# A change to a kernel

A Trainium2 kernel in raw Bass. Each change is traced through the code before it is run; then its result is given, and at the end why.

## The inputs

From the reference program:

~~~python
kernel_name = 'mk_adj_preln_d4_adj_r2_ff6ac5'
~~~

The reference program's inputs, by name, type and shape:

~~~text
x: float32 [8, 1024, 128]
adj: int32 [1024, 1024]
L0_gnn_Wq: float32 [128, 128]
L0_gnn_bq: float32 [128]
L0_gnn_Wk: float32 [128, 128]
L0_gnn_bk: float32 [128]
L0_gnn_Wv: float32 [128, 128]
L0_gnn_bv: float32 [128]
L0_gnn_Wo: float32 [128, 128]
L0_gnn_bo: float32 [128]
L0_gnn_gamma: float32 [128]
L0_gnn_beta: float32 [128]
L1_gnn_W: float32 [128, 128]
L1_gnn_a: float32 [256, 1]
L2_gnn_W: float32 [128, 128]
L2_gnn_a: float32 [256, 1]
L3_gnn_mlp1_w: float32 [128, 256]
L3_gnn_mlp1_b: float32 [256]
L3_gnn_mlp2_w: float32 [256, 128]
L3_gnn_mlp2_b: float32 [128]
L3_gnn_W_fc: float32 [256, 256]
L3_gnn_a_fc: float32 [512, 1]
L3_gnn_W_hand: float32 [128, 128]
L3_gnn_a_hand: float32 [256, 1]
~~~

## The kernel

This version passes the check below. Parts that the changes do not touch are left out, as marked.

~~~python
import math
from contextlib import ExitStack
import concourse.bass as bass
from concourse import mybir
F32 = mybir.dt.float32
F32R = mybir.dt.float32r
BF16 = mybir.dt.bfloat16
I32 = mybir.dt.int32
ALU = mybir.AluOpType
ACT = mybir.ActivationFunctionType
AX_X = mybir.AxisListType.X
P = 128
# ... lines 13 to 16 left out
def nth(b, per, k):
    return b * per + k
# ... lines 19 to 37 left out
def pipelined(eng, batches, step, lead):
    looped = batches - lead
    assert looped % 2 == 0 and looped >= 2
    with eng.Fori(0, looped // 2) as pair:
        for s in (0, 1):
            step(pair * 2 + s, s, pair, lead)
    for b in range(looped, batches):
        step(b, b % 2, b // 2, batches - 1 - b)
def masks_phase(nc, adj, clip_high, edge_bias, ident, NT, N):
    with ExitStack() as ctx:
        ph = Phase(nc, ctx, "high" if clip_high is not None else "bias")
# ... lines 49 to 95 left out
                for c in range(NT):
                    dve.wait_ge(turn_done, c + 1)
                    dve.tensor_scalar(clip_high[:, c, :], turned[:, c % 2, 0:N], CLIP_HI - CLIP_LO, CLIP_LO, ALU.mult,
                                      ALU.add).then_inc(high_made, 1)
class Norm:
    def __init__(self, ph, NT, F, buffers=2):
        self.ph, self.NT, self.F = ph, NT, F
        self.x = ph.sb("ln_x", [P, buffers, NT, F])
        self.stats = ph.sb("ln_stats", [P, NT, 6])
        self.mv = ph.sb("ln_mean_var", [P, NT, 2])
        self.var_eps = ph.sb("ln_var_eps", [P, NT])
        self.rstd = ph.sb("ln_rstd", [P, NT])
        self.minus_half = ph.sb("ln_minus_half", [P, NT])
        self.nmr = ph.sb("ln_minus_mean_rstd", [P, NT])
        self.y = ph.sb("ln_y", [P, NT, F])
        self.x_here = [ph.sem(f"x_here{i}") for i in range(buffers)]
        self.stats_made = ph.sem("ln_stats_made")
        self.mv_made = ph.sem("ln_mv_made")
        self.eps_added = ph.sem("ln_eps_added")
        self.rstd_made = ph.sem("ln_rstd_made")
        self.const_made = ph.sem("ln_const_made")
        self.nmr_made = ph.sem("ln_nmr_made")
        self.y_made = ph.sem("ln_y_made")
    def vector(self, dve, b, s, turn):
        self.statistics(dve, b, s, turn)
        self.scale(dve, b, s)
    def statistics(self, dve, b, s, turn):
        NT = self.NT
        dve.wait_ge(self.x_here[s], nth(turn, 16, 16))
        for t in range(NT):
            dve.bn_stats(self.stats[:, t, :], self.x[:, s, t, :]).then_inc(self.stats_made, 1)
        self.ph.wait_apart(dve, self.stats_made, nth(b, NT, NT))
        for t in range(NT):
            dve.bn_aggr(self.mv[:, t, :], self.stats[:, t, :]).then_inc(self.mv_made, 1)
        dve.wait_ge(self.mv_made, nth(b, NT, NT))
        dve.tensor_scalar(self.var_eps[:], self.mv[:, :, 1], LN_EPS, None, ALU.add).then_inc(self.eps_added, 1)
    def scale(self, dve, b, s):
        NT = self.NT
        dve.wait_ge(self.rstd_made, nth(b, 1, 1))
        for t in range(NT):
            dve.tensor_scalar(self.y[:, t, :], self.x[:, s, t, :], self.mv[:, t, 0:1], self.rstd[:, t:t + 1],
                              ALU.subtract, ALU.mult).then_inc(self.y_made, 1)
    def minus_mean(self, dve, b):
# ... lines 139 to 144 stand in the diff
    def gpsimd(self, pool, b):
        pool.wait_ge(self.eps_added, nth(b, 1, 1))
        pool.tensor_tensor(self.rstd[:], self.var_eps[:], self.minus_half[:], ALU.pow).then_inc(self.rstd_made, 1)
def gat_phase(nc, tag, B, N, F, edge_bias, ident, W, a, x_in, x_out, kind, resid=None, hT_in=None):
    NT = N // P
    HB = NT // 2
    FE = F + 1
    normed = kind != "hand"
    TB = NT
    with ExitStack() as ctx:
        ph = Phase(nc, ctx, tag)
        wa = ph.sb("wa", [P, FE + P])
        w_in = ph.sb("w_in", [P, F])
        wT = ph.sb("wT", [P, F])
        a_in = ph.sb("a_in", [F, 2])
        wa2 = ph.sb("wa2", [P, 1])
        ln = Norm(ph, NT, F, buffers=1)
        x = ph.sb("x", [P, 2, NT, F])
        x_here = [ph.sem("x_again0"), ph.sem("x_again1")]
        if not normed:
            rs = ph.sb("rs", [P, 2, NT, F])
            rs_here = [ph.sem("rs_here0"), ph.sem("rs_here1")]
            hT_here = ph.sem("hT_here")
        hT = ph.sb("hT", [P, N])
        H = ph.sb("H", [P, 2, NT, FE])
        s2row = ph.sb("s2row", [P, N])
        s2row4 = ph.sb("s2row4", [P, N])
        y = ph.sb("y", [P, NT, N])
        u = ph.sb("u", [P, NT])
        s1m4 = ph.sb("s1m4", [P, NT])
        z = ph.sb("z", [P, NT])
        mx = ph.sb("mx", [P, NT])
        shift = ph.sb("shift", [P, NT])
        t_buf = ph.sb("t_buf", [P, TB, N])
        pr = ph.sb("pr", [P, NT, N])
        den = ph.sb("den", [P, 2, NT])
        rden = ph.sb("rden", [P, NT])
        prT = ph.sb("prT", [P, 2, NT, P])
        v = ph.sb("v", [P, 2, HB, F])
        vneg = ph.sb("vneg", [P, 2, HB, F])
        vexp = ph.sb("vexp", [P, 2, HB, F])
        res = ph.sb("res", [P, 2, HB, F])
        minus1 = ph.sb("minus1", [P, 1])
        minus1_made = ph.sem("minus1_made")
        work = ph.ps("work", [P, 2, 512])
        turned = ph.ps("turned", [P, 2, N])
        acc = ph.ps("acc", [P, 2, HB, F])
        w_here = ph.sem("w_here")
        w_turned = ph.sem("w_turned")
        wT_made = ph.sem("wT_made")
        wa_done = ph.sem("wa_done")
        wa_copied = ph.sem("wa_copied")
        wext_made = ph.sem("wext_made")
        work_full = ph.sem("work_full")
        hT_made = ph.sem("hT_made")
        s2_made = ph.sem("s2_made")
        H_made = ph.sem("H_made")
        y_max = ph.sem("y_max")
        s1m4_made = ph.sem("s1m4_made")
        z_made = ph.sem("z_made")
        mx_made = ph.sem("mx_made")
        shift_made = ph.sem("shift_made")
        t_made = ph.sem("t_made")
        pr_made = ph.sem("pr_made")
        turn_done = ph.sem("turn_done")
        prT_made = ph.sem("prT_made")
        weighed = ph.sem("weighed")
        rden_made = ph.sem("rden_made")
        v_made = ph.sem("v_made")
        vneg_made = ph.sem("vneg_made")
        vexp_made = ph.sem("vexp_made")
        vexp2_made = ph.sem("vexp2_made")
        sum_made = ph.sem("sum_made")
        sum2_made = ph.sem("sum2_made")
        res_made = ph.sem("res_made")
        stored = [ph.sem("stored0"), ph.sem("stored1")]
        block = ctx.enter_context(nc.Block())
        JOBS = 5 if normed else 4
        H_JOBS = [(0, 3), (3, 3), (6, 2)]
# ... lines 224 to 230 stand in the diff
            for k in range(2):
                sp.dma_start(a_in[:, k:k + 1], a[k * F:(k + 1) * F, :]).then_inc(w_here, 16)
            def load(b, s):
                sp.dma_start(x[:, s, :, :], rows(x_in, b)).then_inc(x_here[s], 16)
                if not normed:
                    sp.dma_start(rs[:, s, :, :], rows(resid, b)).then_inc(rs_here[s], 16)
            def load_input(b):
                first = isinstance(b, int) and b == 0
                if normed:
                    if not first:
                        ph.wait_apart(sp, ln.y_made, nth(b, NT, 0))
                    sp.dma_start(ln.x[:, 0, :, :], rows(x_in, b)).then_inc(ln.x_here[0], 16)
                else:
                    if not first:
                        ph.wait_apart(sp, work_full, nth(b, JOBS, 0))
                    sp.dma_start(hT[:], hT_in[b]).then_inc(hT_here, 16)
            load_input(0)
            load(0, 0)
            load_input(1)
# ... lines 250 to 259 stand in the diff
            pipelined(sp, B, step, 4)
            for k in range(2):
                sp.wait_ge(stored[k], 16 * B + 16)
        @block.gpsimd
        def _(pool):
            pool.sem_inc(weighed, 2)
            pool.sem_inc(prT_made, 2)
            pool.sem_inc(v_made, NT)
            pool.sem_inc(rden_made, 1)
            for k in range(2):
                pool.sem_inc(stored[k], 16)
            if kind == "hand":
                pool.memset(minus1[:], -1.0).then_inc(minus1_made, 1)
            if normed:
# ... lines 274 to 283 stand in the diff
            dve.wait_ge(w_turned, 1)
            dve.tensor_copy(wT[:], work[:, 0, 0:F]).then_inc(wT_made, 1)
            dve.tensor_copy(wa[:, 0:F], w_in[:]).then_inc(wext_made, 1)
            dve.wait_ge(wa_done, 1)
            dve.tensor_copy(wa2[:], work[:, 1, 1:2]).then_inc(wa_copied, 1)
            dve.tensor_copy(wa[:, F:FE], work[:, 1, 0:1]).then_inc(wext_made, 1)
            dve.wait_ge(wa_copied, 1)
            dve.tensor_copy(wa[:, FE:FE + P], wa2[:].broadcast_to([P, P])).then_inc(wext_made, 1)
            def maxima(b, t0, t1):
                if t0 == 0 and (not isinstance(b, int) or b > 0):
                    dve.wait_ge(t_made, nth(b, NT, 0))
                if t0 == 0:
                    ph.wait_apart(dve, s2_made, nth(b, 2, 2))
                for t in range(t0, t1):
                    dve.tensor_tensor_reduce(y[:, t, :], s2row[:], edge_bias[:, t, :], 1.0, -3.0e38, ALU.add,
                                             ALU.max, u[:, t:t + 1]).then_inc(y_max, 1)
            def shifts(b, s):
                dve.wait_ge(H_made, nth(b, 3, 3))
                if not isinstance(b, int) or b > 0:
                    dve.wait_ge(t_made, nth(b, NT, 0))
                s1 = H[:, s, :, F]
                dve.tensor_scalar(s1m4[:], s1, -4.0, None, ALU.mult).then_inc(s1m4_made, 1)
                dve.wait_ge(y_max, nth(b, NT, NT))
                dve.tensor_tensor(z[:], s1, u[:], ALU.add).then_inc(z_made, 1)
                dve.wait_ge(z_made, nth(b, 1, 1))
                dve.scalar_tensor_tensor(out=mx[:], in0=z[:], scalar=SLOPE, in1=z[:], op0=ALU.mult,
                                         op1=ALU.max).then_inc(mx_made, 1)
                dve.wait_ge(mx_made, nth(b, 1, 1))
                if not isinstance(b, int) or b > 0:
                    dve.wait_ge(pr_made, nth(b, NT, 0))
                dve.tensor_tensor(shift[:], s1, mx[:], ALU.subtract).then_inc(shift_made, 1)
                dve.wait_ge(s1m4_made, nth(b, 1, 1))
            def t_tile(b, t):
                if not isinstance(b, int) or b > 0 or t >= TB:
                    dve.wait_ge(pr_made, nth(b, NT, t + 1 - TB))
                dve.scalar_tensor_tensor(out=t_buf[:, t % TB, :], in0=s2row4[:], scalar=s1m4[:, t:t + 1],
                                         in1=y[:, t, :], op0=ALU.max, op1=ALU.add).then_inc(t_made, 1)
            def divide(b, s, k):
                if k == 0:
                    dve.wait_ge(pr_made, nth(b, NT, NT))
                    dve.reciprocal(rden[:], den[:, s, :]).then_inc(rden_made, 1)
                    dve.wait_ge(rden_made, nth(b, 1, 1) + 1)
                dve.wait_ge(weighed, nth(b, NT, (k + 1) * HB) + 2)
                dve.wait_ge(stored[k], nth(b, 16, 16))
                for q in range(HB):
                    t = k * HB + q
                    dve.tensor_scalar(v[:, k, q, :], acc[:, k, q, :], rden[:, t:t + 1], None,
                                      ALU.mult).then_inc(v_made, 1)
                dve.wait_ge(v_made, nth(b, NT, (k + 1) * HB) + NT)
                if kind != "plain":
                    dve.tensor_scalar(vneg[:, k, :, :], v[:, k, :, :], 0.0, None, ALU.min).then_inc(vneg_made, 1)
            def post(b, s, half, k):
                xs = x[:, s, k * HB:(k + 1) * HB, :]
                if k == 0:
                    dve.wait_ge(x_here[s], nth(half, 16, 16))
                if kind == "plain":
                    dve.tensor_tensor(res[:, k, :, :], v[:, k, :, :], xs, ALU.add).then_inc(res_made, 1)
                    return
                dve.wait_ge(vexp_made, nth(b, 2, k + 1))
                dve.scalar_tensor_tensor(out=v[:, k, :, :], in0=v[:, k, :, :], scalar=0.0, in1=vexp[:, k, :, :],
                                         op0=ALU.max, op1=ALU.add).then_inc(sum_made, 1)
                dve.wait_ge(sum_made, nth(b, 2, k + 1))
                if kind == "elu":
                    dve.scalar_tensor_tensor(out=res[:, k, :, :], in0=v[:, k, :, :], scalar=-1.0, in1=xs,
                                             op0=ALU.add, op1=ALU.add).then_inc(res_made, 1)
                    return
                if k == 0:
                    dve.wait_ge(rs_here[s], nth(half, 16, 16))
                dve.scalar_tensor_tensor(out=vneg[:, k, :, :], in0=v[:, k, :, :], scalar=-1.0,
                                         in1=rs[:, s, k * HB:(k + 1) * HB, :], op0=ALU.add,
                                         op1=ALU.add).then_inc(sum2_made, 1)
# ... lines 355 to 405 stand in the diff
                    act.wait_ge(t_made, nth(b, NT, 0))
                act.activation(s2row[:], whole, ACT.Copy).then_inc(s2_made, 1)
                act.activation(s2row4[:], whole, ACT.Copy, scale=4.0).then_inc(s2_made, 1)
            def take_H(b, s):
                for i, (t0, n) in enumerate(H_JOBS):
                    act.wait_ge(work_full, nth(b, JOBS, JOBS - 2 + i))
                    act.activation(H[:, s, t0:t0 + n, :],
                                   work[:, i % 2, 0:n * FE].rearrange("p (t f) -> p t f", t=n),
                                   ACT.Copy).then_inc(H_made, 1)
            def exps(b, s, t):
                act.wait_ge(t_made, nth(b, NT, t + 1))
                if t == 0:
                    act.wait_ge(shift_made, nth(b, 1, 1))
                    if not isinstance(b, int) or b > 0:
                        act.wait_ge(rden_made, nth(b, 1, 0))
                if not isinstance(b, int) or b > 0:
                    act.wait_ge(turn_done, nth(b, NT, t + 1 - NT))
                act.activation(pr[:, t, :], t_buf[:, t % TB, :], ACT.Exp, bias=shift[:, t:t + 1], scale=SLOPE,
                               accum_out=den[:, s, t:t + 1]).then_inc(pr_made, 1)
            def evac(b, t):
                act.wait_ge(turn_done, nth(b, NT, t + 1))
                act.wait_ge(weighed, nth(b, NT, t + 1))
                act.activation(prT[:, t % 2, :, :].rearrange("p a n -> p (a n)"), turned[:, t % 2, :],
                               ACT.Copy).then_inc(prT_made, 1)
            def vexp_half(b, k):
                if kind == "plain":
                    return
                act.wait_ge(vneg_made, nth(b, 2, k + 1))
                act.activation(vexp[:, k, :, :], vneg[:, k, :, :], ACT.Exp).then_inc(
                    vexp_made if kind == "elu" else vexp2_made, 1)
                if kind == "hand":
                    act.wait_ge(vexp2_made, nth(b, 2, k + 1))
                    act.activation(vexp[:, k, :, :], vexp[:, k, :, :], ACT.Exp, bias=minus1[:]).then_inc(vexp_made, 1)
# ... lines 439 to 450 stand in the diff
            evac(0, 1)
            def step(b, s, pair, left):
                for what in ORDER.split():
                    n = int(what[1:] or 0)
                    if what[0] == "e":
                        evac(b, n)
                    elif what[0] == "n" and left >= 1:
                        evac(b + 1, n)
                    elif what[0] == "v":
# ... lines 460 to 465 stand in the diff
                        take_s2(b + 2)
                    elif what == "H" and left >= 2:
                        take_H(b + 2, s)
            pipelined(act, B, step, 2)
        @block.tensor
        def _(pe):
            pe.wait_ge(w_here, 48)
            pe.transpose(work[:, 0, 0:P], w_in[:], ident[:]).then_inc(w_turned, 1)
            pe.wait_ge(wT_made, 1)
            pe.matmul(work[:, 1, 0:2], wT[:], a_in[:], start=True, stop=True).then_inc(wa_done, 1)
            pe.wait_ge(wext_made, 3)
            def turn_y(b):
                if normed:
                    pe.wait_ge(ln.y_made, nth(b, NT, NT))
                    if not isinstance(b, int) or b > 0:
                        pe.wait_ge(H_made, nth(b, 3, 0))
                    for t in range(NT):
                        last = pe.transpose(work[:, t // 4, (t % 4) * P:(t % 4 + 1) * P], ln.y[:, t, :], ident[:])
                    last.then_inc(work_full, 1)
            def s2_product(b):
                if normed:
                    pe.wait_ge(hT_made, nth(b, 1, 1))
                else:
                    pe.wait_ge(hT_here, nth(b, 16, 16))
                    if not isinstance(b, int) or b > 0:
                        pe.wait_ge(H_made, nth(b, 3, 0))
                for k in range(2):
                    last = pe.matmul(work[:, k, :], wa[:, FE:FE + P], hT[:, k * 512:(k + 1) * 512], start=True,
                                     stop=True)
                last.then_inc(work_full, 1)
            def H_products(b):
                for i, (t0, n) in enumerate(H_JOBS):
                    if i == 0:
                        pe.wait_ge(s2_made, nth(b, 2, 2))
                    if i == 2:
                        pe.wait_ge(H_made, nth(b, 3, 1))
                    for t in range(t0, t0 + n):
                        last = pe.matmul(work[:, i % 2, (t - t0) * FE:(t - t0 + 1) * FE], hT[:, t * P:(t + 1) * P],
                                         wa[:, 0:FE], start=True, stop=True)
                    last.then_inc(work_full, 1)
            def turn(b, t):
                pe.wait_ge(pr_made, nth(b, NT, t + 1))
                pe.wait_ge(prT_made, nth(b, NT, t + 1))
                for j in range(NT):
                    last = pe.transpose(turned[:, t % 2, j * P:(j + 1) * P], pr[:, t, j * P:(j + 1) * P], ident[:])
                last.then_inc(turn_done, 1)
            def weigh(b, s, t):
                k, q = t // HB, t % HB
                pe.wait_ge(prT_made, nth(b, NT, t + 1) + 2)
                if q == 0:
                    pe.wait_ge(v_made, nth(b, NT, (k + 1) * HB))
                for j in range(NT):
                    last = pe.matmul(acc[:, k, q, :], prT[:, t % 2, j, :], H[:, s, j, 0:F], start=(j == 0),
                                     stop=(j == NT - 1))
                last.then_inc(weighed, 1)
            for b in range(2):
                turn_y(b)
                s2_product(b)
                H_products(b)
            def step(b, s, pair, left):
                turn(b, 0)
# ... lines 527 to 535 stand in the diff
                    H_products(b + 2)
            pipelined(pe, B, step, 2)
def fc_phase(nc, tag, B, N, F, ident, mlp1_w, mlp1_b, W, a, mlp2_w, mlp2_b, x_in, hT_out, h_out):
    NT = N // P
    HB = NT // 2
    W2 = 2 * F
    with ExitStack() as ctx:
        ph = Phase(nc, ctx, tag)
        ln = Norm(ph, NT, F)
        w1 = ph.sb("w1", [P, W2])
        b1 = ph.sb("b1", [P, 2])
        w_in = ph.sb("w_in", [P, 2, W2])
        wT = ph.sb("wT", [P, 2, W2])
        a_in = ph.sb("a_in", [P, 2, 2])
        wx = ph.sb("wx", [P, 2, W2 + 1])
        wa1 = ph.sb("wa1", [P, 2, 1])
        wa1_wide = ph.sb("wa1_wide", [P, 2, P])
        w2 = ph.sb("w2", [P, 2, F])
        b2 = ph.sb("b2", [P, 1])
        minus1 = ph.sb("minus1", [P, 1])
        hT = ph.sb("hT", [P, N])
        o1T = ph.sb("o1T", [P, 2, 2, N])
        H = ph.sb("H", [P, 2, NT, W2 + 2])
        f2max = ph.sb("f2max", [P, 1])
        G = ph.sb("G", [P, 1])
        mG8 = ph.sb("mG8", [P, 1])
        mG2 = ph.sb("mG2", [P, 1])
        E = ph.sb("E", [P, NT])
        D = ph.sb("D", [P, NT])
        F_raw = ph.sb("F_raw", [P, N])
        F_row = ph.sb("F_row", [P, N])
        prT = ph.sb("prT", [P, 2, NT, N])
        rden = ph.sb("rden", [P, NT])
        v = ph.sb("v", [P, 2, HB, W2])
        vexp = ph.sb("vexp", [P, 2, HB, W2])
        g = ph.sb("g", [P, 2, HB, W2])
        g2T = ph.sb("g2T", [P, 2, N])
        o2T = ph.sb("o2T", [P, 2, 512])
        o2 = ph.sb("o2", [P, 2, HB, F])
        work = ph.ps("work", [P, 2, 512])
        acc = ph.ps("acc", [P, 2, 512])
        gT_ps = ph.ps("gT_ps", [P, 2, 512])
        m2_ps = ph.ps("m2_ps", [P, 512])
        nat_ps = ph.ps("nat_ps", [P, HB, F])
# ... lines 580 to 586 left out
        work_full = ph.sem("work_full")
        hT_made = ph.sem("hT_made")
# ... lines 589 to 613 left out
        JOBS = 8
# ... lines 615 to 618 left out
        def _(sp):
# ... lines 620 to 632 left out
            sp.wait_ge(ln.y_made, nth(0, NT, NT))
            load(2, 0)
            def step(b, s, pair, left):
                if left >= 3:
                    ph.wait_apart(sp, ln.y_made, nth(b + 1, NT, NT))
# ... lines 638 to 643 left out
            pipelined(sp, B, step, 4)
            for k in range(2):
                sp.wait_ge(o2T_stored[k], 16 * B + 16)
                sp.wait_ge(o2_stored[k], 16 * B + 16)
        @block.gpsimd
        def _(pool):
# ... lines 650 to 654 left out
            for s_ in range(2):
                pool.memset(H[:, s_, :, W2 + 1:W2 + 2], 1.0).then_inc(ones_made, 1)
# ... lines 657 to 663 left out
            def step(b, s, pair, left):
                if left >= 2:
                    ln.gpsimd(pool, b + 2)
                if left >= 1:
                    reduce_G(b + 1)
            pipelined(pool, B, step, 2)
        @block.vector
        def _(dve):
# ... lines 672 to 683 left out
            def norm(b, s):
                if not isinstance(b, int) or b > 0:
                    dve.wait_ge(work_full, nth(b, JOBS, 1 - JOBS))
                ln.scale(dve, b, s)
            def top_f2(b, s):
                dve.wait_ge(H_made, nth(b, 4, 4))
                if not isinstance(b, int) or b > 0:
                    dve.wait_ge(G_made, nth(b, 1, 0))
                dve.tensor_reduce(f2max[:], H[:, s, :, 0], AX_X, ALU.max).then_inc(f2max_made, 1)
            def minus_G(b):
                dve.wait_ge(G_made, nth(b, 1, 1))
                if not isinstance(b, int) or b > 0:
# ... lines 696 to 698 left out
            def cut_F(b):
                dve.wait_ge(F_made, nth(b, 1, 1))
                if not isinstance(b, int) or b > 0:
# ... lines 702 to 729 left out
            for b in range(2):
                ln.statistics(dve, b, b, 0)
                norm(b, b)
# ... lines 733 to 738 left out
            def step(b, s, pair, left):
                more, n, o = left >= 1, b + 1, 1 - s
                divide(b, 2)
                if left >= 2:
                    ln.statistics(dve, b + 2, s, pair + 1)
                divide(b, 3)
                negative(b, 0)
                if left >= 2:
                    norm(b + 2, s)
# ... lines 748 to 768 left out
            pipelined(dve, B, step, 2)
        @block.scalar
        def _(act):
            two = lambda ap: ap.rearrange("p a n -> p (a n)")
            def take_hT(b):
                act.wait_ge(work_full, nth(b, JOBS, 1))
                act.activation(hT[:], two(work[:]), ACT.Relu).then_inc(hT_made, 1)
            def take_o1(b, s, c):
                act.wait_ge(work_full, nth(b, JOBS, 2 + c))
                if c == 0 and (not isinstance(b, int) or b > 0):
                    act.wait_ge(g2T_made, nth(b, 2, 0))
                act.activation(o1T[:, s, c, :], two(work[:]), ACT.Relu, bias=b1[:, c:c + 1]).then_inc(o1_made, 1)
            def take_H(b, s, i):
                act.wait_ge(work_full, nth(b, JOBS, 4 + i))
                act.activation(H[:, s, 2 * i:2 * i + 2, 0:W2 + 1], work[:, :, 0:W2 + 1], ACT.Copy).then_inc(H_made, 1)
            def exp_f2(b, s):
                act.wait_ge(mG_made, nth(b, 2, 2))
                if not isinstance(b, int) or b > 0:
                    act.wait_ge(prT_made, nth(b, NT, 0))
                act.activation(E[:], H[:, s, :, 0], ACT.Exp, bias=mG8[:], scale=1.0 - SLOPE).then_inc(ED_made, 1)
                act.activation(D[:], H[:, s, :, 0], ACT.Exp, bias=mG2[:], scale=SLOPE).then_inc(ED_made, 1)
            def exp_f1(b):
                act.wait_ge(work_full, nth(b, JOBS, 8))
                if not isinstance(b, int) or b > 0:
                    act.wait_ge(F_cut, nth(b, 1, 0))
                act.activation(F_raw[:], two(work[:]), ACT.Exp, bias=mG8[:], scale=-(1.0 - SLOPE)).then_inc(F_made, 1)
            def elu_exps(b, k):
# ... lines 796 to 798 left out
                act.activation(vexp[:, k, :, :], vexp[:, k, :, :], ACT.Exp, bias=minus1[:]).then_inc(exp2_made, 1)
            def take_o2T(b, k):
# ... lines 801 to 803 left out
                act.activation(o2T[:, k, :], m2_ps[:], ACT.Relu, bias=b2[:]).then_inc(o2T_made, 1)
            def take_o2(b, k):
                act.wait_ge(nat_done, nth(b, 2, k + 1) + 2)
                act.wait_ge(o2_stored[k], nth(b, 16, 16))
                act.activation(o2[:, k, :, :], nat_ps[:], ACT.Copy).then_inc(o2_made, 1)
            act.wait_ge(w_here, 16 * 10)
            act.wait_ge(ones_made, 3)
            take_hT(0)
# ... lines 812 to 817 left out
            take_hT(1)
            take_o1(1, 1, 0)
            def step(b, s, pair, left):
                more, n, o = left >= 1, b + 1, 1 - s
# ... lines 822 to 835 left out
                if left >= 2:
                    take_hT(b + 2)
                take_o2(b, 1)
                if left >= 2:
                    take_o1(b + 2, s, 0)
            pipelined(act, B, step, 2)
        @block.tensor
        def _(pe):
# ... lines 844 to 857 left out
            def job(b, s, n):
                if n == 0:
                    pe.wait_ge(ln.y_made, nth(b, NT, NT))
                    if not isinstance(b, int) or b > 0:
# ... lines 862 to 864 left out
                elif n in (1, 2):
                    pe.wait_ge(hT_made, nth(b, 1, 1))
# ... lines 867 to 869 left out
                    for k in range(2):
                        last = pe.matmul(work[:, k, :], w1[:, c * P:(c + 1) * P], hT[:, k * 512:(k + 1) * 512],
                                         start=True, stop=True)
                elif n < 7:
# ... lines 874 to 889 left out
                last.then_inc(work_full, 1)
            def weigh(b, s, t, half):
                if half == 0:
                    pe.wait_ge(v_made, nth(b, NT, t + 1))
                for j in range(half * HB, (half + 1) * HB):
                    if t == 0:
                        pe.wait_ge(prT_made, nth(b, NT, j + 1))
                    last = pe.matmul(acc[:, t % 2, 0:W2 + 1], prT[:, s, j, t * P:(t + 1) * P],
                                     H[:, s, j, 1:W2 + 2], start=(j == 0), stop=(j == NT - 1))
# ... lines 899 to 920 left out
            for n in range(JOBS):
# ... lines 922 to 927 left out
            def step(b, s, pair, left):
                more = left >= 1
                for i in range(2 * (NT - 2)):
                    weigh(b, s, 2 + i // 2, i % 2)
                    if more and i + 2 < JOBS:
# ... lines 933 to 947 left out
                if left >= 2:
                    job(b + 2, s, 0)
                turn_o2(b, 1)
                if left >= 2:
                    job(b + 2, s, 1)
            pipelined(pe, B, step, 2)
class Jobs:
# ... lines 955 to 960 left out
    def __init__(self, B):
        self.B = B
    def does(self, b):
        if not isinstance(b, int):
            return True, True, True
        return b + 1 < self.B, 1 <= b <= self.B, b >= 2
# ... lines 967 to 974 left out
    def half_before(self, b):
        if isinstance(b, int) and (b <= 2 or b >= self.B - 1):
# ... lines 977 to 987 left out
def attention_phase(nc, tag, B, N, F, heads, clip_high, ident, Wq, bq, Wk, bk, Wv, bv, Wo, bo, gamma, beta, x_in,
                    h_scratch, x_out):
    NT = N // P
# ... lines 991 to 993 left out
    SCALE = 1.0 / math.sqrt(D)
    jobs = Jobs(B)
    with ExitStack() as ctx:
        ph = Phase(nc, ctx, tag)
        ln = Norm(ph, NT, F, buffers=1)
# ... lines 999 to 1004 left out
        hT = ph.sb("hT", [P, N])
# ... lines 1006 to 1015 left out
        rec = hT[:, 0:HALF]
# ... lines 1017 to 1037 left out
        work_full = ph.sem("work_full")
# ... lines 1039 to 1073 left out
        def run_slots(eng, slot):
            for b in range(2):
                slot(b, b % 2, *jobs.does(b))
            with eng.Fori(0, (B - 4) // 2) as pair:
                for s in range(2):
                    slot(pair * 2 + (2 + s), s, True, True, True)
            for b in range(B - 2, B + 2):
                slot(b, b % 2, *jobs.does(b))
        def ahead(b):
            return not isinstance(b, int) or b + 2 < B
        def later(b, least=1):
            return not isinstance(b, int) or b >= least
        @block.sync
        def _(sp):
            def load(b):
                sp.dma_start(ln.x[:, 0, :, :], rows(x_in, b)).then_inc(ln.x_here[0], 16)
            def store_h(b):
                ph.wait_apart(sp, ln.y_made, nth(b, NT, NT))
# ... lines 1092 to 1130 left out
            sp.wait_ge(stored, 16 * B)
# ... lines 1132 to 1179 left out
        def _(dve):
# ... lines 1181 to 1202 left out
            def do_job(job, b, s):
# ... lines 1204 to 1216 left out
                dve.wait_ge(work_full, jobs.count(b, job))
# ... lines 1218 to 1220 left out
                elif kind == "R":
# ... lines 1222 to 1247 left out
            ln.statistics(dve, 0, 0, 0)
            ln.minus_mean(dve, 0)
            for u in range(16):
                for j in jobs.at(-1, u):
                    do_job(j, -1, 1)
            ln.statistics(dve, 1, 0, 1)
            clip(0, 0, 0)
            clip(0, 0, 1)
            ln.minus_mean(dve, 1)
            def slot(b, s, prep, finish, late):
                for u in range(UN):
                    if u <= 1 and finish:
                        reciprocals(b - 1, u)
                    if u == 4 and late:
                        z_minus_mean(b - 2)
                    for j in jobs.at(b, u):
                        do_job(j, b, s)
                    if isinstance(b, int) and b >= B:
                        pass
                    elif u + 1 < UN:
                        clip(b, u + 1, 0)
                        clip(b, u + 1, 1)
                    elif prep:
                        clip(b + 1, 0, 0)
                        clip(b + 1, 0, 1)
                    for j in jobs.tail(b, u):
                        do_job(j, b, s)
                    if u == 13 and ahead(b):
                        ln.statistics(dve, b + 2, 0, b + 2)
                    if u == 15 and ahead(b):
                        ln.minus_mean(dve, b + 2)
                    if u == 2 and late:
                        z_statistics(b)
            run_slots(dve, slot)
        @block.scalar
        def _(act):
            def exps(b, u, p):
                act.wait_ge(qk_done, nth(b, 2 * UN, 2 * u + p + 1))
                if not isinstance(b, int) or b > 0 or u >= 2:
                    act.wait_ge(pv_done, nth(b, UN, u - 1))
                act.activation(wt[:, u % 2, 2 * p:2 * p + 2, :], scores[:, 2 * p:2 * p + 2, :], ACT.Exp,
                               scale=SCALE).then_inc(exp_made, 1)
            def take_ctx(b, s, u, slot_b):
                act.wait_ge(pv_done, nth(b, UN, u + 1))
                if u > 0 and jobs.does(b)[1]:
                    act.wait_ge(work_used[jobs.bank(b, ("R", u))], jobs.uses(b, ("R", u)))
                elif u == 0 and later(b, 2):
# ... lines 1295 to 1307 stand in the diff
                    act.activation(z[:, t, :], z[:, t, :], ACT.Identity, bias=z_nmr[:, t:t + 1],
                                   scale=z_rstd[:, t:t + 1]).then_inc(z_normed, 1)
            def do_job(job, b):
                kind, k = job
                if kind not in ("turn", "q", "k"):
                    return
                cols = slice(k * HALF, (k + 1) * HALF)
                bank = jobs.bank(b, job)
                act.wait_ge(work_full, jobs.count(b, job))
                if kind == "turn":
                    if k == 0 and later(b):
                        act.wait_ge(rec_split, nth(b, 1, 0))
                    act.activation(hT[:, cols], work[:, bank, :], ACT.Copy).then_inc(work_used[bank], 1)
                else:
                    n = 16 * 4 * heads
                    if kind == "k":
                        act.wait_ge(q_stacked, nth(b + 1, n, n))
                    elif not isinstance(b, int) or b >= 0:
                        act.wait_ge(k_stacked, nth(b + 1, n, 0))
                    act.activation(hi[:, cols], work[:, bank, :], ACT.Identity,
                                   bias=(bias_q if kind == "q" else bias_k)[:]).then_inc(hi_made, 1)
            act.wait_ge(w_here, 16 * WEIGHT_DMAS)
            normalise(0)
            for u in range(16):
                for j in jobs.at(-1, u):
                    do_job(j, -1)
            act.wait_ge(pick_rounded, 1)
            exps(0, 0, 0)
            exps(0, 0, 1)
            def slot(b, s, prep, finish, late):
                attend = not isinstance(b, int) or b < B
                for u in range(UN):
                    if attend and u >= 1:
                        take_ctx(b, s, u - 1, b)
                    if u == 0 and finish:
                        take_ctx(b - 1, 1 - s, UN - 1, b)
                        act.activation(rec, sums[:], ACT.Copy).then_inc(sums_out, 1)
                    for j in jobs.at(b, u):
                        do_job(j, b)
                    if attend and u + 1 < UN:
                        exps(b, u + 1, 0)
                        exps(b, u + 1, 1)
                    elif attend and prep:
                        exps(b + 1, 0, 0)
                        exps(b + 1, 0, 1)
                    if u == 0 and prep:
                        normalise(b + 1)
# ... lines 1355 to 1358 left out
        def _(pe):
# ... lines 1360 to 1364 left out
            def scores_of(b, s, u):
# ... lines 1366 to 1370 left out
                for p in range(2):
                    if not isinstance(b, int) or b > 0 or u > 0:
# ... lines 1373 to 1391 left out
            def do_job(job, b):
# ... lines 1393 to 1398 left out
                if kind == "turn":
                    if k == 0:
                        pe.wait_ge(ln.y_made, nth(b + 1, NT, NT))
                    for t in range(4):
                        last = pe.transpose(dst[:, t * P:(t + 1) * P], ln.y[:, 4 * k + t, :], ident[:])
                elif kind == "q" or kind == "k":
                    pe.wait_ge(work_used[jobs.bank(b, ("turn", k))], jobs.uses(b, ("turn", k)))
                    last = pe.matmul(dst, wT[:, 0 if kind == "q" else 1, :], hT[:, cols], start=True, stop=True)
                elif kind == "v":
                    for t in range(4):
                        last = pe.matmul(dst[:, t * P:(t + 1) * P], hT[:, (4 * k + t) * P:(4 * k + t + 1) * P],
                                         wT[:, 2, :], start=True, stop=True)
                elif kind == "R":
# ... lines 1412 to 1422 left out
                last.then_inc(work_full, 1)
# ... lines 1424 to 1429 left out
            def slot(b, s, prep, finish, late):
                attend = not isinstance(b, int) or b < B
                for u in range(UN):
# ... lines 1433 to 1436 left out
                    elif attend and prep:
# ... lines 1438 to 1443 left out
def program(nc, x, adj, L0, L1, L2, L3, out):
    B, N, F = x.shape
    NT = N // P
    x1 = nc.dram_tensor("x1", (B, N, F), F32).ap()
    x2 = nc.dram_tensor("x2", (B, N, F), F32).ap()
    x3 = nc.dram_tensor("x3", (B, N, F), F32).ap()
    h0 = nc.dram_tensor("h0", (B, N, F), F32).ap()
    o2 = nc.dram_tensor("o2", (B, N, F), F32).ap()
    o2T = nc.dram_tensor("o2T", (B, F, N), F32).ap()
    mlp1_w, mlp1_b, mlp2_w, mlp2_b, W_fc, a_fc, W_hand, a_hand = L3
    with ExitStack() as ctx:
        ident = ctx.enter_context(nc.sbuf_tensor("ident", [P, P], F32))
        with ExitStack() as first:
            clip_high = first.enter_context(nc.sbuf_tensor("clip_high", [P, NT, N], F32))
            masks_phase(nc, adj, clip_high, None, ident, NT, N)
            attention_phase(nc, "att", B, N, F, HEADS, clip_high, ident, *L0, x, h0, x1)
        edge_bias = ctx.enter_context(nc.sbuf_tensor("edge_bias", [P, NT, N], BF16))
        masks_phase(nc, adj, None, edge_bias, ident, NT, N)
        gat_phase(nc, "gat1", B, N, F, edge_bias, ident, *L1, x1, x2, "elu")
        gat_phase(nc, "gat2", B, N, F, edge_bias, ident, *L2, x2, x3, "plain")
        fc_phase(nc, "fc", B, N, F, ident, mlp1_w, mlp1_b, W_fc, a_fc, mlp2_w, mlp2_b, x3, o2T, o2)
        gat_phase(nc, "hand", B, N, F, edge_bias, ident, W_hand, a_hand, x3, out, "hand", o2, o2T)
# ... lines 1466 to 1486 left out
~~~

## The check

Each version is built for the chip and then run in the instruction-level simulator with its race detector on. The run must end, and the outputs must be finite and agree with the reference within bounds. A version can fail by a data race, a semaphore race, a deadlock, NaN or inf, wrong values, a read of memory that it has not written, or a refusal by the build. The simulator fills memory that was never written with NaN and refuses most reads of bytes that still belong to an earlier tile.

## Change 1, to the kernel above

~~~diff
--- before.py
+++ after.py
@@ -139,6 +139,11 @@
         dve.wait_ge(self.rstd_made, nth(b, 1, 1))
         dve.scalar_tensor_tensor(out=self.nmr[:], in0=self.mv[:, :, 0], scalar=-1.0, in1=self.rstd[:],
                                  op0=ALU.mult, op1=ALU.mult).then_inc(self.nmr_made, 1)
+    def relu(self, act, b, s):
+        act.wait_ge(self.nmr_made, nth(b, 1, 1))
+        for t in range(self.NT):
+            act.activation(self.y[:, t, :], self.x[:, s, t, :], ACT.Relu, bias=self.nmr[:, t:t + 1],
+                           scale=self.rstd[:, t:t + 1]).then_inc(self.y_made, 1)
     def gpsimd_consts(self, pool):
         pool.memset(self.minus_half[:], -0.5).then_inc(self.const_made, 1)
         pool.wait_ge(self.const_made, 1)
@@ -224,7 +229,10 @@
         NPOST = {"plain": 0, "elu": 1, "hand": 1}[kind]
         def rows(dram, b):
             return dram[b].rearrange("(t p) f -> p t f", p=P)
-        ORDER = "e2 x0 x1 e3 h x2 e4 s x3 v0 e5 x4 x5 e6 x6 e7 x7 H n0 n1 v1"
+        if normed:
+            ORDER, S2_AT = "y e2 x0 h e3 x1 s e4 x2 x3 v0 e5 x4 x5 e6 x6 e7 x7 H n0 n1 v1", 3
+        else:
+            ORDER, S2_AT = "e2 x0 x1 e3 x2 e4 s x3 v0 e5 x4 x5 e6 x6 e7 x7 H n0 n1 v1", 4
         @block.sync
         def _(sp):
             sp.dma_start(w_in[:], W).then_inc(w_here, 16)
@@ -250,10 +258,12 @@
             load(1, 1)
             load_input(2)
             def step(b, s, pair, left):
+                if normed and left >= 3:
+                    load_input(b + 3)
                 for k in range(2):
                     ph.wait_apart(sp, res_made, nth(b, 2, k + 1))
                     sp.dma_start(rows(x_out, b)[:, k * HB:(k + 1) * HB, :], res[:, k, :, :]).then_inc(stored[k], 16)
-                    if k == 0 and left >= 3:
+                    if k == 0 and left >= 3 and not normed:
                         load_input(b + 3)
                 if left >= 2:
                     load(b + 2, s)
@@ -274,10 +284,11 @@
                 ln.gpsimd_consts(pool)
                 ln.gpsimd(pool, 0)
                 ln.gpsimd(pool, 1)
+                ln.gpsimd(pool, 2)
                 def step(b, s, pair, left):
-                    if left >= 2:
-                        ln.gpsimd(pool, b + 2)
-                pipelined(pool, B, step, 2)
+                    if left >= 3:
+                        ln.gpsimd(pool, b + 3)
+                pipelined(pool, B, step, 4)
         @block.vector
         def _(dve):
             dve.wait_ge(w_here, 48)
@@ -355,51 +366,52 @@
                 dve.wait_ge(sum2_made, nth(b, 2, k + 1))
                 dve.scalar_tensor_tensor(out=res[:, k, :, :], in0=vneg[:, k, :, :], scalar=0.0, in1=xs,
                                          op0=ALU.max, op1=ALU.add).then_inc(res_made, 1)
-            def norm(b):
-                if not isinstance(b, int) or b > 0:
-                    dve.wait_ge(work_full, nth(b, JOBS, 1 - JOBS))
-                ln.scale(dve, b, 0)
             if normed:
-                ln.statistics(dve, 0, 0, 0)
-                norm(0)
-                ln.statistics(dve, 1, 0, 1)
-                norm(1)
+                for b in range(2):
+                    ln.statistics(dve, b, 0, b)
+                    ln.minus_mean(dve, b)
             maxima(0, 0, NT)
             shifts(0, 0)
             for t in range(NT):
                 t_tile(0, t)
+            if normed:
+                ln.statistics(dve, 2, 0, 2)
+                ln.minus_mean(dve, 2)
             maxima(1, 0, NT)
             shifts(1, 1)
             t_tile(1, 0)
             def step(b, s, pair, left):
-                if left >= 2 and normed:
-                    ln.statistics(dve, b + 2, 0, b + 2)
                 if left >= 1:
-                    for t in range(1, 3):
-                        t_tile(b + 1, t)
-                if left >= 2 and normed:
-                    norm(b + 2)
-                if left >= 1:
-                    for t in range(3, NT):
+                    for t in range(1, NT):
                         t_tile(b + 1, t)
                 divide(b, s, 0)
                 if left >= 2:
                     maxima(b + 2, 0, 3)
                 post(b, s, pair, 0)
+                if left >= 3 and normed:
+                    ln.statistics(dve, b + 3, 0, b + 3)
                 if left >= 2:
                     maxima(b + 2, 3, NT)
+                if left >= 3 and normed:
+                    ln.minus_mean(dve, b + 3)
+                if left >= 2:
                     shifts(b + 2, s)
                     t_tile(b + 2, 0)
                 divide(b, s, 1)
                 post(b, s, pair, 1)
-            pipelined(dve, B, step, 2)
+            pipelined(dve, B, step, 4)
         @block.scalar
         def _(act):
             whole = work[:].rearrange("p a n -> p (a n)")
+            def normalise(b):
+                if normed:
+                    if not isinstance(b, int) or b > 0:
+                        act.wait_ge(work_full, nth(b, JOBS, 1 - JOBS))
+                    ln.relu(act, b, 0)
             def take_hT(b):
                 if normed:
                     act.wait_ge(work_full, nth(b, JOBS, 1))
-                    act.activation(hT[:], whole, ACT.Relu).then_inc(hT_made, 1)
+                    act.activation(hT[:], whole, ACT.Copy).then_inc(hT_made, 1)
             def take_s2(b):
                 act.wait_ge(work_full, nth(b, JOBS, JOBS - 3))
                 if not isinstance(b, int) or b > 0:
@@ -439,12 +451,14 @@
             act.wait_ge(wext_made, 3)
             if kind == "hand":
                 act.wait_ge(minus1_made, 1)
+            normalise(0)
             take_hT(0)
             take_s2(0)
             take_H(0, 0)
+            normalise(1)
+            take_hT(1)
             for t in range(NT):
                 exps(0, 0, t)
-            take_hT(1)
             take_s2(1)
             take_H(1, 1)
             evac(0, 0)
@@ -460,6 +474,8 @@
                         vexp_half(b, n)
                     elif what[0] == "x" and left >= 1:
                         exps(b + 1, 1 - s, n)
+                    elif what == "y" and left >= 2:
+                        normalise(b + 2)
                     elif what == "h" and left >= 2:
                         take_hT(b + 2)
                     elif what == "s" and left >= 2:
@@ -527,9 +543,9 @@
                 for t in range(NT):
                     if t + 1 < NT:
                         turn(b, t + 1)
-                    if left >= 2 and t == 3:
+                    if left >= 2 and t == S2_AT - 1:
                         turn_y(b + 2)
-                    if left >= 2 and t == 4:
+                    if left >= 2 and t == S2_AT:
                         s2_product(b + 2)
                     weigh(b, s, t)
                 if left >= 2:
@@ -1295,13 +1311,10 @@
                     act.wait_ge(added, nth(b - 1, UN - 2, 0))
                 act.activation(unit(s, u), ctx_ps[:], ACT.Copy).then_inc(ctx_out, 1)
             def normalise(b):
-                act.wait_ge(ln.nmr_made, nth(b, 1, 1))
                 if later(b):
                     act.wait_ge(work_full, jobs.count(b - 2, ("turn", 1)))
                     act.wait_ge(h_stored, nth(b, 16, 0))
-                for t in range(NT):
-                    act.activation(ln.y[:, t, :], ln.x[:, 0, t, :], ACT.Relu, bias=ln.nmr[:, t:t + 1],
-                                   scale=ln.rstd[:, t:t + 1]).then_inc(ln.y_made, 1)
+                ln.relu(act, b, 0)
             def normalise_z(b):
                 act.wait_ge(z_nmr_made, nth(b, 1, 1))
                 for t in range(NT):
~~~

### Trace

Step 1. Hunks in order.
- `Norm.relu`: ScalarE waits `nmr_made`, reads `x`, `nmr`, `rstd`, writes `y`, increments `y_made`.
- `ORDER`/`S2_AT`: the normed list gains `y` and moves `h` and `s` earlier. `hand` loses only `h`.
- SP: the normed `load_input(b + 3)` moves to the head of the step.
- Pool: `ln.gpsimd(pool, 2)` in the prelude, `b + 3` in the loop, lead 4.
- VectorE: `norm` is gone. `statistics` and `minus_mean` run for 0, 1, 2, then `b + 3`, lead 4.
- ScalarE: `normalise` added; `take_hT` uses Copy; `take_hT(1)` precedes `exps(0, 0, t)`.
- PE: `turn_y` at t=2 and `s2_product` at t=3 when normed.
- Attention: `normalise` calls `ln.relu`, so its `nmr_made` wait moves after two others.

Step 2. Values. The old path wrote (x-mean)*rstd, transposed it and applied Relu on evacuation. The new path computes relu(rstd*x + nmr), with nmr = -mean*rstd, then transposes and copies. Relu commutes with transposition. In the printed gat code only `turn_y` reads `ln.y`; the residual uses the separate `x` buffer. The activation form with [P,1] bias and scale is the one attention already used. ScalarE computes func(scale*in+bias), as the Trainium skill's "ScalarE: Activation LUTs" states. Operands are legal.

Step 3. Is `ln.y` overwritten before PE has read it? The removed `norm` waited `work_full >= nth(b, JOBS, 1 - JOBS)`. `normalise` has the same wait: b=1 gives 1, b=2 gives 6, general b gives 5(b-1)+1. Each value is `turn_y(b-1)` finished. No wait was lost.

Step 4. Can the single `ln.x`, `mv`, `rstd` and `nmr` be overwritten early? `load_input(b)` waits `y_made >= 8b`, which now means all eight relus of b-1 have completed. Those relus waited `nmr_made >= b`, which follows `minus_mean(b-1)`, the pool's rstd and the bn_stats reads. `statistics(b)` waits `x_here[0] >= 16b+16`, so it starts after that DMA. Every writer of `stats`, `mv`, `var_eps`, `rstd` and `nmr` for b therefore follows every reader for b-1. The same chain keeps later increments of `x_here`, `nmr_made` and `y_made` behind the earlier waits of SP, VectorE and ScalarE. PE's `y_made` wait in `turn_y(b-1)` is covered by step 3.

Step 5. Prelude, checked for deadlock.
- VectorE: statistics(0), pool rstd(0), minus_mean(0), then statistics(1) needs `x_here >= 32`, hence `y_made >= 8`.
- ScalarE needs only `wext_made >= 3` (VectorE issued these first) and then runs `normalise(0)`. Load 1 is released.
- PE runs turn_y(0), s2_product(0), H_products(0). ScalarE take_hT(0), take_s2(0) and take_H(0) follow.
- `normalise(1)` needs work_full 1 and nmr_made 2; VectorE does minus_mean(1) before maxima(0), so it arrives.
- `take_hT(1)` needs work_full 6. PE's turn_y(1) needs y_made 16 and H_made 3, both present. The count 6 follows H_products(0), so hT is free.
- `exps(0,...)` then need t_made 1..8. VectorE needs s2_made 2 and H_made 3, both already given.
- VectorE statistics(2) needs load 2, which needs y_made 16: met. maxima(1) waits s2_made 4, and ScalarE issues take_s2(1) after its exps, whose inputs VectorE has already produced. It closes.

Step 6. Middle step b, ScalarE order against PE.
- `y`: work_full 5(b+1)+1 comes from turn_y(b+1) one PE step back; nmr_made b+3 comes from VectorE's step b-1, or the prelude for 2.
- `e2`: turn(2) and weigh(0) need only evacuations 0 and 1.
- `x0`: t_tile(b+1,0) and shifts(b+1) are from VectorE's previous step.
- `h`: work_full 5(b+2)+1 is turn_y(b+2) at t=2, behind turn(3) and weigh(1). turn(3) needs prT_made 8b+4, that is evacuation 1; weigh(1) needs 8b+4 too. PE is not waiting for e3, so `h` is reachable.
- `e3`: turn(3) is issued and weigh(1) done.
- `s`: s2_product(b+2) at t=3 is behind turn(4) and weigh(2), both needing evacuation 2 only, and hT_made b+3. take_s2 also waits t_made 8(b+2): VectorE starts its step with t_tile(b+1,1..7), needing pr_made up to 8b+8, done in the previous step.
- `e4` needs turn(4) and weigh(2), both ahead of weigh(3).
All are satisfiable.

Step 7. VectorE in step b: divide(b,0) needs weigh(3), hence evacuation 3, before `v0`. maxima(b+2) needs s2_made from `s`, which precedes `v0`. post(b,0) needs `v0`. statistics(b+3) needs load b+3, which SP issues at the head of step b once relu(b+2) is done. SP's step b-1 ended on res_made 2b, already given by post(b-1,1). minus_mean(b+3) is fed by pool step b. shifts(b+2) needs `H`, which follows `x7` and does not depend on divide(b,1). No cycle is left.

Step 8. Does the earlier PE work collide on `work` banks? turn_y(b+2) waits H_made 3(b+2), the end of take_H(b+1). s2_product waits hT_made, after both banks were read. H_products waits s2_made 2(b+3), and its third job waits the first take_H. Bank access is ordered by semaphore at each handover. `hT` is rewritten only after work_full from turn_y(b+2), later on PE than H_products(b+1). `s2row` and `s2row4` are protected by the t_made wait, since maxima(b+1) and all t_tiles precede it.

Step 9. Ends of loops. Lead 4 is already used by SP, so B-4 is even and at least 2. Inside the loop left=4; the tail has 3,2,1,0. At b=B-4, SP, pool and VectorE all handle B-1; afterwards none does. ScalarE and PE keep lead 2 and handle b+2 up to B-1. Each input b is loaded, measured, scaled and turned exactly once.

Step 10. `hand`: S2_AT=4 gives t==3 and t==4 as before, `h` was a no-op there, SP keeps its k==0 place, and VectorE's lead changes only unrolling. `plain` skips vexp, and its res path is untouched. In attention, three conjunctive waits only change order, and `ln.relu(act, b, 0)` reads the same slot. `Phase.wait_apart` is left out; its uses here keep the old targets.

Step 11. No fault was found. The riskiest new access is ScalarE reading `ln.x`/`nmr` while SP and VectorE prepare the next input. The line `ph.wait_apart(sp, ln.y_made, nth(b, NT, 0))` closes it, with the `x_here` wait behind it. The version is expected to pass.

Verdict before the run: it passes the check (chance of passing: 88 in 100).

### Result

The version passed the check.

## Why change 1 passed

A near version deadlocked:

~~~text
DeadlockException: Deadlock detected!
simulate(): machine quiescent with 14 timeline(s) still parked — deadlock:
  Core 0: DVE waits for SP, SP waits for ACT, ACT waits for DVE.
  The program has branches, so an instruction said to be still to come may never run.
  Core 0: DVE is stuck at I-6795 (BNStats, kernel.py:126): gat1_x_here0 (Sem101) is 32 and must be >= 48. SP I-6589 (DMACopy, kernel.py:247) would add 16, but comes 1 instruction after I-6588, where SP is stuck; 3 more instructions would add to it.
  Core 0: SP is stuck at I-6588 (EventSe
~~~

From that version to this one:

~~~diff
--- before.py
+++ after.py
@@ -230,5 +230,8 @@
         def rows(dram, b):
             return dram[b].rearrange("(t p) f -> p t f", p=P)
-        ORDER = "y e2 x0 x1 e3 h x2 e4 s x3 v0 e5 x4 x5 e6 x6 e7 x7 H n0 n1 v1"
+        if normed:
+            ORDER, S2_AT = "y e2 x0 h e3 x1 s e4 x2 x3 v0 e5 x4 x5 e6 x6 e7 x7 H n0 n1 v1", 3
+        else:
+            ORDER, S2_AT = "e2 x0 x1 e3 x2 e4 s x3 v0 e5 x4 x5 e6 x6 e7 x7 H n0 n1 v1", 4
         @block.sync
         def _(sp):
@@ -365,5 +368,5 @@
                                          op0=ALU.max, op1=ALU.add).then_inc(res_made, 1)
             if normed:
-                for b in range(3):
+                for b in range(2):
                     ln.statistics(dve, b, 0, b)
                     ln.minus_mean(dve, b)
@@ -372,4 +375,7 @@
             for t in range(NT):
                 t_tile(0, t)
+            if normed:
+                ln.statistics(dve, 2, 0, 2)
+                ln.minus_mean(dve, 2)
             maxima(1, 0, NT)
             shifts(1, 1)
@@ -450,8 +456,8 @@
             take_s2(0)
             take_H(0, 0)
+            normalise(1)
+            take_hT(1)
             for t in range(NT):
                 exps(0, 0, t)
-            normalise(1)
-            take_hT(1)
             take_s2(1)
             take_H(1, 1)
@@ -538,7 +544,7 @@
                     if t + 1 < NT:
                         turn(b, t + 1)
-                    if left >= 2 and t == 3:
+                    if left >= 2 and t == S2_AT - 1:
                         turn_y(b + 2)
-                    if left >= 2 and t == 4:
+                    if left >= 2 and t == S2_AT:
                         s2_product(b + 2)
                     weigh(b, s, t)
~~~

The tight place is the prelude, where one `ln.x` slot links three queues. `statistics(2)` waits `x_here[0]` at 48. SP issues load 2 only after `ln.y_made` reaches `nth(2, NT, 0)` = 16, which is the end of `normalise(1)`. In this version ScalarE issues `normalise(1)` before `exps(0, 0, t)`. VectorE also issues `ln.statistics(dve, 2, 0, 2)` only after the eight `t_tile(0, t)`.

The near version had both orders reversed: `for b in range(3)` ahead of `maxima(0, 0, NT)`, and `normalise(1)` behind the exps. VectorE then waited for load 2, SP for relu 1, and ScalarE for `t_made` of batch 0, which VectorE had not yet issued. The message shows this: a BNStats with `gat1_x_here0` at 32, needing 48, and the ring DVE, SP, ACT. The exact ScalarE wait is cut off; it is likely the `t_made` wait of `exps(0, 0, 0)`.

By the printed waits, either move alone would open this ring (not run). The rule comes from the code and the message: each queue issues in order, so a wait must not precede, on its own queue, an instruction that its producer chain needs. Reuse of the slots is kept safe by the `y_made` and `work_full` waits.

On a chip. No chip run of this version is shown, and a pass in the simulator leaves that open.

The trace in hindsight. The forecast was right. Step 5 decided it: it walked load 2, `normalise(1)` and the batch 0 exps in queue order.

Step 6 is false in one detail: "turn(2) and weigh(0) need only evacuations 0 and 1". Both wait `prT_made` at 8b+3; with the initial 2 that is 8b+1 real increments, so evacuation 0 alone. The conclusion stands.

The other counts recompute: 5(b-1)+1, 8b, 6, 16, 8b+4, 8b+8 and 2b. Step 10 leaves the body of `wait_apart` open, and the result settles it for the simulator only. Step 11 named the right access, but its fault would be an early overwrite; the sister run failed instead by the order of waits around it.

To carry over. When a normalisation with a single input slot moves to another engine, follow the prelude in each queue's order: the statistics of batch n need its load, the load needs the normalise of batch n-1, and that normalise must not sit behind work that waits for what the statistics' queue issues later.
